# A change to a kernel

A Trainium2 kernel in Tile for eight cores. Each change is traced through the code before it is run; then its result is given, and at the end why.

## The inputs

From the reference program:

~~~python
kernel_name = 'mk_decoder_preln_d1_seqx_r4_b7de1d'
~~~

The reference program's inputs, by name, type and shape, before any split over the cores:

~~~text
x: bfloat16 [2, 512, 1024]
ctx_4096: bfloat16 [2, 1024, 1024]
L0_attn_W_in: bfloat16 [4096, 1024]
L0_attn_conv_w: bfloat16 [2048, 4]
L0_attn_conv_b: bfloat16 [2048]
L0_attn_Wx: bfloat16 [96, 2048]
L0_attn_dt_ln_w: bfloat16 [64]
L0_attn_b_ln_w: bfloat16 [16]
L0_attn_c_ln_w: bfloat16 [16]
L0_attn_Wdt: bfloat16 [2048, 64]
L0_attn_dt_bias: bfloat16 [2048]
L0_attn_A: bfloat16 [2048, 16]
L0_attn_D_param: bfloat16 [2048]
L0_attn_W_out: bfloat16 [1024, 2048]
L0_xattn_x1_scale: bfloat16 [1]
L0_xattn_x1_zp: bfloat16 [1]
L0_xattn_x2_scale: bfloat16 [1]
L0_xattn_x2_zp: bfloat16 [1]
L0_ffn_w_gate: bfloat16 [2752, 1024]
L0_ffn_w_up: bfloat16 [2752, 1024]
L0_ffn_w_down: bfloat16 [1024, 2752]
~~~

## The kernel

This version passes the check below.

~~~python
from contextlib import ExitStack
import concourse.bass as bass
import concourse.tile as tile
from concourse import mybir
from concourse.replica_groups import PhysicalAddress, logical_to_physical_core_id
from concourse.kernels.custom_comms.operand import get_peer_info
from concourse.dve_ops import TENSOR_TENSOR_REDUCE_ADD_MAX
BF = mybir.dt.bfloat16
F16 = mybir.dt.float16
F32 = mybir.dt.float32
U8 = mybir.dt.uint8
ALU = mybir.AluOpType
ACT = mybir.ActivationFunctionType
AX = mybir.AxisListType
ALL = [list(range(8))]
MAGIC = 1536.0
def input_shard_spec():
    q4 = ("core_b", "hbm")
    all8 = ("core_a", "core_b", "hbm")
    return {
        "x": ("core_a", None, None),
        "ctx_4096": ("core_a", None, None),
        "L0_attn_conv_w": (q4, None),
        "L0_attn_conv_b": (q4,),
        "L0_attn_Wx": (None, q4),
        "L0_attn_Wdt": (q4, None),
        "L0_attn_dt_bias": (q4,),
        "L0_attn_A": (q4, None),
        "L0_attn_D_param": (q4,),
        "L0_attn_W_out": (all8, None),
        "L0_ffn_w_gate": (all8, None),
        "L0_ffn_w_up": (all8, None),
        "L0_ffn_w_down": (all8, None),
    }
def peers(arm):
    rank = arm.logical % 8
    chip = [PhysicalAddress.from_phys(logical_to_physical_core_id(arm.logical - rank + r, arm.node_id_4), node_id=arm.node_id_4)
            for r in range(8)]
    return rank, chip, lambda a, b: get_peer_info(chip[a], chip[b]).peer_dma_mask
def to_rank0(tc, cc, sem, dst, src):
    for arm in tc.SwitchCoreId([mybir.EngineType.Pool], n=128):
        rank, chip, mask = peers(arm)
        cc.remote_dma(dst[:, rank], src, remote_sem=sem, pid=chip[0].pnc, routing_id=chip[0].rid, dma_engine_mask=mask(rank, 0))
        if rank == 0:
            cc.wait_inc(sem, sum(bin(mask(r, 0)).count("1") for r in range(8)), acquire=[dst])
def to_batch(tc, cc, sem, dst, src):
    for arm in tc.SwitchCoreId([mybir.EngineType.Pool], n=128):
        rank, chip, mask = peers(arm)
        group = range(rank - rank % 4, rank - rank % 4 + 4)
        for i in range(4):
            to = rank - rank % 4 + (rank + 1 + i) % 4
            cc.remote_dma(dst[:, rank % 4], src, remote_sem=sem, pid=chip[to].pnc, routing_id=chip[to].rid, dma_engine_mask=mask(rank, to))
        cc.wait_inc(sem, sum(bin(mask(r, rank)).count("1") for r in group), acquire=[dst])
def kernel(tc: tile.TileContext, ins: dict, outs: list) -> None:
    nc = tc.nc
    V, S, G, T = nc.vector, nc.scalar, nc.gpsimd, nc.tensor
    out = outs[0]
    pid = nc.partition_id()
    q = pid % 4
    b4 = (pid // 4) * 4
    es = ExitStack()
    P = es.enter_context(tc.sbuf_pool(name="P", bufs=1))
    X_es, O_es, SC_es, PRE_es = ExitStack(), ExitStack(), ExitStack(), ExitStack()
    XP = X_es.enter_context(tc.sbuf_pool(name="XP", bufs=1, side="right"))
    DR = es.enter_context(tc.tile_pool(name="DR", bufs=1, space=bass.MemoryType.DRAM))
    psY = es.enter_context(tc.psum_pool(name="psY", bufs=2))
    psT = es.enter_context(tc.psum_pool(name="psT", bufs=2))
    PSA_es, PSB_es = ExitStack(), ExitStack()
    psa = [PSA_es.enter_context(tc.psum_pool(name="psA", bufs=4))]
    def bank(shape=(128, 512), dt=F32):
        return psa[0].tile(list(shape), dt, name="bank")
    def ybank():
        return psY.tile([128, 512], F32, name="ybank")
    def tbank(dt=BF):
        return psT.tile([128, 1024], dt, name="tbank")
    def bcast(stream, dst, src, pattern="R p f -> S p R f", kind="repeat"):
        with tc.collective(replica_groups=ALL, shared_outs=[dst], sems=1, stream=stream) as cc:
            inc = cc.remote_dma_broadcast_einops(dst, src, remote_sem=cc.sems[0], **{kind: pattern})
            cc.wait_inc(cc.sems[0], inc, acquire=[dst])
    ident = P.tile([128, 128], BF, name="ident")
    ident16 = P.tile([128, 128], F16, name="ident16")
    ones = P.tile([128, 128], BF, name="ones")
    mhalf = P.tile([128, 8], F32, name="mhalf")
    nmagic = P.tile([128, 1], F32, name="nmagic")
    pmagic = P.tile([128, 1], F32, name="pmagic")
    qs_b = P.tile([128, 4], BF, name="qs_b")
    qs = P.tile([128, 4], F32, name="qs")
    qinv = P.tile([128, 4], F32, name="qinv")
    nzp = P.tile([128, 2], F32, name="nzp")
    s12 = P.tile([128, 1], F32, name="s12")
    s11 = P.tile([128, 1], F32, name="s11")
    A_sb = P.tile([128, 4, 16], F32, name="A_sb")
    vecs = P.tile([128, 12], F32, name="vecs")
    diagD = P.tile([128, 4, 128], BF, name="diagD")
    wdtT = P.tile([64, 4, 128], BF, name="wdtT")
    dtT = P.tile([64, 512], BF, name="dtT")
    bcn = P.tile([128, 4, 32], BF, name="bcn")
    CT = P.tile([16, 512], BF, name="CT")
    u = P.tile([128, 4, 512], BF, name="u")
    gate = P.tile([128, 4, 512], BF, name="gate")
    xo = P.tile([128, 1024], BF, name="xo")
    yrecv = [P.tile([128, 8, 128], BF, name=f"yrecv{c}") for c in range(4)]
    ys = [P.tile([128, 2, 512], BF, name=f"ys{i}") for i in range(2)]
    snds = {}
    def new_snd(tag):
        snds[tag] = P.tile([128, 2816], BF, name="snd_" + tag, tag="snd", bufs=2)
    ctxq = XP.tile([128, 8, 1024], BF, name="ctxq")
    V.memset(ones[:], 1.0)
    V.memset(mhalf[:], -0.5)
    for y in ys:
        V.memset(y[:], 0.0)
    V.memset(nmagic[:], -MAGIC)
    V.memset(pmagic[:], MAGIC)
    G.affine_select(out=ident[:], in_=ones[:], compare_op=ALU.is_equal, fill=0.0, base=0,
                    pattern=[[-1, 128]], channel_multiplier=1)
    S.preload_act_table_set("silu_and_others")
    PE_E, ACT_E, DVE_E, POOL_E, SP_E = (mybir.EngineType.PE, mybir.EngineType.Activation, mybir.EngineType.DVE,
                                        mybir.EngineType.Pool, mybir.EngineType.SP)
    def keep_warm(n, ps=None):
        ps = bank()[:] if ps is None else ps
        for _ in range(n):
            m = T.matmul(ps.rearrange("p (a t) -> p a t", a=4), ones[:], ones[:].unsqueeze(1).to_broadcast([128, 4, 128]), start=True, stop=True)
        return m
    RW_es, P2_es = ExitStack(), ExitStack()
    RW = RW_es.enter_context(tc.sbuf_pool(name="RW", bufs=1, side="right"))
    raw_g = RW.tile([128, 3, 1024], BF, name="raw_g", tag="gd", bufs=1)
    raw_u = RW.tile([128, 3, 1024], BF, name="raw_u")
    R2 = P2_es.enter_context(tc.sbuf_pool(name="PRE2", bufs=1, side="right"))
    xT = R2.tile([128, 8, 512], BF, name="xT")
    wTg = R2.tile([128, 4, 8, 128], BF, name="wTg")
    raw_o = R2.tile([128, 2048], BF, name="raw_o")
    craw67 = [R2.tile([128, 1024], BF, name=f"craw{k}") for k in (6, 7)]
    R = PRE_es.enter_context(tc.sbuf_pool(name="PRE", bufs=1))
    x_sb = R.tile([128, 4, 1024], BF, name="x_sb")
    xns = [R.tile([128, 1024], BF, name=f"xn{i}") for i in range(4)]
    dconv = R.tile([128, 2, 4, 128], BF, name="dconv")
    up = [R.tile([128, 516], BF, name=f"up{c}") for c in range(4)]
    wi = [R.tile([128, 1024], BF, name=f"wi{c}") for c in range(8)]
    wT = [R.tile([128, 8, 128], BF, name=f"wT{c}") for c in range(4)]
    craw = [R.tile([128, 1024], BF, name=f"craw{k}") for k in range(6)] + craw67
    acc = [R.tile([128, 512], F32, name=f"acc{c}") for c in range(2)]
    ms_all = tc.manual_schedule(engines={PE_E, ACT_E, DVE_E, POOL_E, SP_E})
    ms_all.__enter__()
    x, W_in, ctx = ins["x"], ins["L0_attn_W_in"], ins["ctx_4096"]
    def load_x(j):
        nc.sync.dma_start(out=x_sb[:, j, :], in_=x[0, j * 128:(j + 1) * 128, :])
    def load_wi(c):
        row = (c // 4) * 2048 + (c % 4) * 128
        nc.sync.dma_start(out=wi[c][:], in_=W_in[bass.ds(q * 512 + row, 128), :])
    def load_ctx(k):
        nc.sync.dma_start(out=craw[k][:], in_=ctx[0, k * 128:(k + 1) * 128, :])
    def load_gu(raw, nm):
        nc.sync.dma_start(out=raw[:, 0:2, :], in_=ins[nm][0:256, :].rearrange("(i p) k -> p i k", p=128))
        nc.sync.dma_start(out=raw[0:88, 2, :], in_=ins[nm][256:344, :])
    cw_b = R.tile([128, 4, 4], BF, name="cw_b")
    vec_b = R.tile([12, 128], BF, name="vec_b")
    wx_b = R.tile([96, 512], BF, name="wx_b")
    wdt_b = R.tile([128, 4, 64], BF, name="wdt_b")
    A_b = R.tile([128, 4, 16], BF, name="A_b")
    bcw_b = R.tile([128, 32], BF, name="bcw_b")
    dtw_b = R.tile([64, 1], BF, name="dtw_b")
    for j in range(3):
        load_x(j)
    load_wi(0)
    load_x(3)
    for c in range(1, 4):
        load_wi(c)
    nc.gpsimd.dma_start(out=cw_b[:], in_=ins["L0_attn_conv_w"].ap().rearrange("(c p) k -> p c k", p=128))
    nc.gpsimd.dma_start(out=vec_b[0:4, :], in_=ins["L0_attn_conv_b"].ap().rearrange("(c p) -> c p", p=128))
    nc.gpsimd.dma_start(out=vec_b[4:8, :], in_=ins["L0_attn_dt_bias"].ap().rearrange("(c p) -> c p", p=128))
    nc.gpsimd.dma_start(out=vec_b[8:12, :], in_=ins["L0_attn_D_param"].ap().rearrange("(c p) -> c p", p=128))
    for i, nm in enumerate(("x1_scale", "x1_zp", "x2_scale", "x2_zp")):
        nc.sync.dma_start(out=qs_b[:, i:i + 1], in_=ins["L0_xattn_" + nm][:].partition_broadcast(128))
    nc.sync.dma_start(out=wx_b[:], in_=ins["L0_attn_Wx"][:, :])
    load_ctx(0)
    load_gu(raw_g, "L0_ffn_w_gate")
    load_ctx(1)
    load_ctx(2)
    load_gu(raw_u, "L0_ffn_w_up")
    for c in range(4, 8):
        load_wi(c)
    load_ctx(3)
    load_ctx(4)
    nc.sync.dma_start(out=wdt_b[:], in_=ins["L0_attn_Wdt"].ap().rearrange("(c p) r -> p c r", p=128))
    nc.sync.dma_start(out=dtw_b[:], in_=ins["L0_attn_dt_ln_w"].ap().rearrange("(r o) -> r o", o=1))
    nc.sync.dma_start(out=bcw_b[:, 0:16], in_=ins["L0_attn_b_ln_w"][:].partition_broadcast(128))
    nc.sync.dma_start(out=bcw_b[:, 16:32], in_=ins["L0_attn_c_ln_w"][:].partition_broadcast(128))
    nc.sync.dma_start(out=A_b[:], in_=ins["L0_attn_A"].ap().rearrange("(c p) n -> p c n", p=128))
    load_ctx(5)
    def pow_rs(mv, pool, tag, s2=None):
        ve = pool.tile([128, 1], F32, name="ve" + tag)
        if s2 is None:
            V.tensor_scalar(ve[:], mv[:, 1:2], 1e-5, None, op0=ALU.add)
        else:
            V.tensor_scalar(ve[:], mv[:, 1:2], 1e-5, s2, op0=ALU.add, op1=ALU.mult)
        rs = pool.tile([128, 1], F32, name="rs" + tag)
        G.tensor_tensor(rs[:], ve[:], mhalf[:, 0:1], op=ALU.pow)
        return rs
    lst = [R.tile([128, 2, 6], F32, name=f"stx{j}") for j in range(4)]
    lmv = [R.tile([128, 2], F32, name=f"mvx{j}") for j in range(4)]
    lrs = [None] * 4
    a1 = R.tile([128, 4], F32, name="a1")
    def bn(j, i):
        V.bn_stats(lst[j][:, i, :], x_sb[:, j, i * 512:(i + 1) * 512])
    def fin(j):
        V.bn_aggr(lmv[j][:], lst[j][:])
        lrs[j] = pow_rs(lmv[j], R, f"x{j}")
    def norm_x(j):
        if j == 2:
            V.tensor_scalar(xns[j][:], x_sb[:, j, :], a1[:, 1:2], lrs[j][:], op0=ALU.add, op1=ALU.mult)
        else:
            V.tensor_scalar(xns[j][:], x_sb[:, j, :], lmv[j][:, 0:1], lrs[j][:], op0=ALU.subtract, op1=ALU.mult)
    def t_x(j, eng):
        pt = psY.tile([128, 1024], BF, name="ybank")
        for k in range(8):
            T.transpose(pt[:, k * 128:(k + 1) * 128], xns[j][:, k * 128:(k + 1) * 128], ident[:])
        return lambda: eng(xT[:, :, j * 128:(j + 1) * 128], pt[:].rearrange("p (k t) -> p k t", k=8))
    def t_wi(c, eng):
        pt = tbank()
        for k in range(8):
            T.transpose(pt[:, k * 128:(k + 1) * 128], wi[c][:, k * 128:(k + 1) * 128], ident[:])
        dst = wT[c][:] if c < 4 else wTg[:, c - 4, :, :]
        return lambda: eng(dst.rearrange("p k t -> p (k t)"), pt[:])
    pin = {}
    def inproj(c, hf):
        if hf == 0:
            pin[c] = bank()
        for k in range(8):
            T.matmul(pin[c][:, hf * 256:(hf + 1) * 256], wT[c][:, k, :], xT[:, k, hf * 256:(hf + 1) * 256],
                     start=(k == 0), stop=(k == 7))
    def evac_up(c, a=0, b=512):
        S.copy(up[c][:, 4 + a:4 + b], pin[c][:, a:b])
    def conv_s(c, a):
        S.activation(acc[c][:, a:a + 256], up[c][:, 1 + a:257 + a], ACT.Copy, scale=cw[:, c, 0:1])
    def conv_v(c, a, k):
        o = acc[c][:, a:a + 256]
        V.scalar_tensor_tensor(o, up[c][:, 1 + k + a:257 + k + a], cw[:, c, k:k + 1], o, op0=ALU.mult, op1=ALU.add)
    def absmax(am, i, p, w):
        V.tensor_reduce(am[0:w, i:i + 1], p, axis=AX.X, op=ALU.max, apply_absolute_value=True)
    def scale_fin(am, n, w, tag):
        if n > 1:
            V.tensor_reduce(am[0:w, n:n + 1], am[0:w, 0:n], axis=AX.X, op=ALU.max)
        a = am[0:w, n:n + 1] if n > 1 else am[0:w, 0:1]
        sw = RW.tile([128, 1], F32, name="sw" + tag)
        V.tensor_scalar(sw[0:w, :], a, 1.0 / 127.0, 1e-8, op0=ALU.mult, op1=ALU.max)
        iw = RW.tile([128, 1], F32, name="iw" + tag)
        V.reciprocal(iw[0:w, :], sw[0:w, :])
        return sw, iw
    GU = ((0, 128), (128, 128), (256, 88))
    DCH = ((0, 1024), (1024, 2048), (2048, 2752))
    am_g = [RW.tile([128, 1], F32, name=f"amg{i}") for i in range(3)]
    am_d = RW.tile([128, 8], F32, name="amd")
    scales = {}
    def absmax_gu(raw, am, i):
        absmax(am[i], 0, raw[0:GU[i][1], i, :], GU[i][1])
    t16 = {}
    am_at = (0, 4, 2)
    am_h = RW.tile([128, 6], F32, name="amh")
    G.memset(am_h[:], 0.0)
    def amu_half(i):
        V.tensor_reduce(am_h[:, i:i + 1], raw_u[:, i // 2, i % 2 * 512:i % 2 * 512 + 512], axis=AX.X, op=ALU.max,
                        apply_absolute_value=True)
    def amu2_half(i):
        V.tensor_reduce(am_h[0:88, 2 + i:3 + i], raw_u[0:88, 2, i * 512:i * 512 + 512], axis=AX.X, op=ALU.max,
                        apply_absolute_value=True)
    def amu1_half(i):
        V.tensor_reduce(am_h[:, 4 + i:5 + i], raw_u[:, 1, i * 512:i * 512 + 512], axis=AX.X, op=ALU.max,
                        apply_absolute_value=True)
    for c in range(4):
        V.memset(up[c][:, 0:4], 0.0)
    keep_warm(12)
    S.activation(xns[2][:], x_sb[:, 2, :], ACT.Copy, accum_out=a1[:, 0:1])
    bn(0, 0)
    bn(0, 1)
    fin(0)
    bn(1, 0)
    bn(1, 1)
    V.tensor_scalar(a1[:, 1:2], a1[:, 0:1], -1.0 / 1024, None, op0=ALU.mult)
    fin(1)
    cw = R.tile([128, 2, 4], F32, name="cw")
    V.tensor_copy(cw[:], cw_b[:, 0:2, :])
    S.activation(xns[2][:], x_sb[:, 2, :], ACT.Square, bias=a1[:, 1:2], accum_out=a1[:, 2:3])
    norm_x(0)
    norm_x(1)
    V.tensor_scalar(a1[:, 3:4], a1[:, 2:3], 1.0 / 1024, 1e-5, op0=ALU.mult, op1=ALU.add)
    lrs[2] = R.tile([128, 1], F32, name="rsx2")
    G.tensor_tensor(lrs[2][:], a1[:, 3:4], mhalf[:, 0:1], op=ALU.pow)
    t_wi(0, S.copy)()
    keep_warm(3)
    t_x(0, V.tensor_copy)()
    t_wi(1, S.copy)()
    t_x(1, V.tensor_copy)()
    t_wi(2, S.copy)()
    norm_x(2)
    bn(3, 0)
    bn(3, 1)
    fin(3)
    G.affine_select(out=dconv[:], in_=cw_b[:, 2:4, :].unsqueeze(3).to_broadcast([128, 2, 4, 128]),
                    compare_op=ALU.is_equal, fill=0.0, base=0, pattern=[[0, 2], [0, 4], [-1, 128]], channel_multiplier=1)
    inproj(0, 0)
    evac_up(0, 0, 256)
    conv_s(0, 0)
    ex2 = t_x(2, S.copy)
    V.tensor_copy(qs[:], qs_b[:])
    V.reciprocal(qinv[:], qs[:])
    ex2()
    norm_x(3)
    V.tensor_scalar(nzp[:, 0:1], qs[:, 1:2], -1.0, None, op0=ALU.mult)
    V.tensor_scalar(nzp[:, 1:2], qs[:, 3:4], -1.0, None, op0=ALU.mult)
    t_wi(3, S.copy)()
    inproj(1, 0)
    evac_up(1, 0, 256)
    conv_s(1, 0)
    wxT = R.tile([128, 4, 96], BF, name="wxT")
    pt = tbank()
    T.transpose(pt[:, 0:12], vec_b[:], ident[0:12, 0:12])
    for c in range(4):
        T.transpose(pt[:, 128 + c * 96:128 + (c + 1) * 96], wx_b[:, c * 128:(c + 1) * 128], ident[0:96, 0:96])
    S.copy(wxT[:].rearrange("p c t -> p (c t)"), pt[:, 128:512])
    def silu_u(c, a, b, src):
        S.activation(u[:, c, a:b], src[:, a:b], ACT.Silu, bias=vecs[:, c:c + 1])
    inproj(2, 0)
    conv_v(0, 0, 1)
    absmax_gu(raw_g, am_g, 0)
    V.tensor_copy(vecs[:], pt[:, 0:12])
    conv_v(0, 0, 2)
    t_x(3, S.copy)()
    conv_v(0, 0, 3)
    for k in (1, 2, 3):
        conv_v(1, 0, k)
    inproj(3, 0)
    inproj(0, 1)
    silu_u(0, 0, 256, acc[0][:])
    evac_up(0, 256, 512)
    conv_s(0, 256)
    inproj(1, 1)
    evac_up(1, 256, 512)
    conv_s(1, 256)
    silu_u(1, 0, 256, acc[1][:])
    V.tensor_mul(s12[:], qs[:, 0:1], qs[:, 2:3])
    V.tensor_mul(s11[:], qs[:, 0:1], qs[:, 0:1])
    is12 = P.tile([128, 1], F32, name="is12")
    V.reciprocal(is12[:], s12[:])
    def ctx_quant(k, both=True):
        q8 = R.tile([128, 1024], U8, name="q8c", bufs=2)
        G.tensor_scalar(q8[:], craw[k][:], qinv[:, 2:3], qs[:, 3:4], op0=ALU.mult, op1=ALU.add)
        def finish():
            G.tensor_scalar(ctxq[:, k, :], q8[:], 1.0, nzp[:, 1:2], op0=ALU.mult, op1=ALU.add)
        if both:
            finish()
        return finish
    def conv_pe(c):
        pc = ybank()
        for k in range(4):
            T.matmul(pc[:], dconv[:, c - 2, k, :], up[c][:, 1 + k:513 + k], start=(k == 0), stop=(k == 3))
        return pc
    def quant_g(i, stage):
        r0, w = GU[i]
        if stage == 0:
            scales["g", i] = scale_fin(am_g[i], 1, w, f"g{i}")
            return
        sw, iw = scales["g", i]
        if stage == 1:
            t16[i] = R.tile([128, 1024], F16, name="t16", bufs=2)
            V.tensor_scalar(t16[i][0:w, :], raw_g[0:w, i, :], iw[0:w, :], MAGIC, op0=ALU.mult, op1=ALU.add)
        else:
            V.tensor_scalar(raw_g[0:w, i, :], t16[i][0:w, :], MAGIC, sw[0:w, :], op0=ALU.subtract, op1=ALU.mult)
    absmax_gu(raw_g, am_g, 1)
    for c, k in ((0, 1), (0, 2), (0, 3), (1, 1), (1, 2), (1, 3)):
        conv_v(c, 256, k)
    ctx_quant(0)
    G.affine_select(out=diagD[:], in_=vecs[:, 8:12].unsqueeze(2).to_broadcast([128, 4, 128]),
                    compare_op=ALU.is_equal, fill=0.0, base=0, pattern=[[0, 4], [-1, 128]], channel_multiplier=1)
    for k in range(1, 4):
        ctx_quant(k)
    inproj(2, 1)
    evac_up(2)
    inproj(3, 1)
    evac_up(3)
    pc2 = conv_pe(2)
    pc3 = conv_pe(3)
    silu_u(0, 256, 512, acc[0][:])
    silu_u(2, 0, 512, pc2[:])
    silu_u(1, 256, 512, acc[1][:])
    silu_u(3, 0, 512, pc3[:])
    for i in range(2):
        amu_half(i)
    absmax_gu(raw_g, am_g, 2)
    pw = bank()
    def pw_mm(i, c):
        for j in range(4):
            T.matmul(pw[:, j * 96:(j + 1) * 96], u[:, c, j * 128:(j + 1) * 128], wxT[:, c, :],
                     start=(i == 0 and j == 0), stop=(i == 3 and j == 3))
    pw_mm(0, 0)
    eg = t_wi(4, S.copy)
    pw_mm(1, 2)
    pw_mm(2, 1)
    pw_mm(3, 3)
    eg()
    part = R.tile([128, 384], BF, name="part")
    V.tensor_copy(part[:], pw[:, 0:384])
    recv = R.tile([128, 4, 384], BF, name="recv")
    with tc.collective(replica_groups=ALL, shared_outs=[recv[:]], sems=1, stream="ssm") as cc:
        to_batch(tc, cc, cc.sems[0], recv[:], part[:])
    ctx_quant(4)
    finish_5 = ctx_quant(5, False)
    def gate_mm(c, ps, k0=0, k1=8):
        for k in range(k0, k1):
            T.matmul(ps[:], wTg[:, c, k, :], xT[:, k, :], start=(k == 0), stop=(k == 7))
    def gate_silu(c, ps):
        return S.activation(gate[:, c, :], ps[:], ACT.Silu)
    pg0 = bank()
    e5 = t_wi(5, S.copy)
    e5()
    e6 = t_wi(6, S.copy)
    gate_mm(0, pg0, 0, 4)
    e6()
    t_wi(7, S.copy)()
    py = [ybank(), None, None, None]
    T.matmul(py[0][:], diagD[:, 0, :], u[:, 0, :], start=True, stop=False)
    quant_g(0, 0)
    quant_g(1, 0)
    for i in range(2):
        quant_g(i, 1)
    nmsw = R.tile([128, 2], F32, name="nmsw")
    V.tensor_scalar(nmsw[:, 0:1], scales["g", 0][0][:], -MAGIC, None, op0=ALU.mult)
    quant_g(1, 2)
    amu1_half(0)
    amu1_half(1)
    amu2_half(0)
    amu = RW.tile([128, 9], F32, name="amu")
    def u_scales(i):
        if i == 0:
            V.tensor_reduce(amu[:, 0:3], am_h[:].rearrange("p (i k) -> p i k", k=2), axis=AX.X, op=ALU.max)
        elif i == 1:
            V.tensor_scalar(amu[:, 3:6], amu[:, 0:3], 1.0 / 127.0, 1e-8, op0=ALU.mult, op1=ALU.max)
        else:
            V.reciprocal(amu[:, 6:9], amu[:, 3:6])
            for b in range(3):
                k = am_at[b] // 2
                scales["u", b] = (amu[:, 3 + k:4 + k], amu[:, 6 + k:7 + k])
    def dequant_g(i):
        S.activation(raw_g[:, i, :], t16[i][:], ACT.Identity, bias=nmsw[:, i:i + 1], scale=scales["g", i][0][:])
    bcw = R2.tile([128, 32], F32, name="bcw")
    dtw = R.tile([64, 1], F32, name="dtw")
    V.tensor_copy(dtw[:], dtw_b[:])
    pss = bank()
    for r in range(4):
        T.matmul(pss[:, 0:384], ident[:], recv[:, r, :],
                 start=(r == 0), stop=(r == 3))
    pt = tbank()
    for c in range(4):
        T.transpose(pt[0:64, c * 128:(c + 1) * 128], wdt_b[:, c, :], ident[:])
    gate_mm(0, pg0, 4, 8)
    keep_warm(6)
    pss3 = pss[:, 0:384].rearrange("p (j f) -> p j f", j=4)
    sq = R2.tile([128, 4, 96], F32, name="sq")
    S.activation(sq[:].rearrange("p j f -> p (j f)"), pss[:, 0:384], ACT.Square)
    dequant_g(0)
    gate_silu(0, pg0)
    ms = R2.tile([128, 12], F32, name="ms")
    V.tensor_reduce(ms[:, 0:4], sq[:, :, 0:64], axis=AX.X, op=ALU.add)
    V.tensor_scalar(ms[:, 0:4], ms[:, 0:4], 1.0 / 64, 1e-6, op0=ALU.mult, op1=ALU.add)
    rss = R2.tile([128, 12], F32, name="rss")
    G.tensor_tensor(rss[:, 0:4], ms[:, 0:4], mhalf[:, 0:4], op=ALU.pow)
    V.tensor_reduce(ms[:, 4:12].rearrange("p (j h) -> p j h", j=4),
                    sq[:, :, 64:96].rearrange("p j (h n) -> p j h n", h=2), axis=AX.X, op=ALU.add)
    V.tensor_scalar(ms[:, 4:12], ms[:, 4:12], 1.0 / 16, 1e-6, op0=ALU.mult, op1=ALU.add)
    G.tensor_tensor(rss[:, 4:12], ms[:, 4:12], mhalf[:], op=ALU.pow)
    finish_5()
    V.tensor_scalar(wdtT[:].rearrange("p c t -> p (c t)"), pt[0:64, 0:512], dtw[:], None, op0=ALU.mult)
    quant_g(2, 0)
    V.tensor_copy(bcw[:], bcw_b[:])
    V.tensor_copy(ident16[:], ident[:])
    V.tensor_copy(A_sb[:], A_b[:])
    dtn = R2.tile([128, 4, 64], BF, name="dtn")
    V.tensor_tensor(dtn[:], pss3[:, :, 0:64], rss[:, 0:4].unsqueeze(2).to_broadcast([128, 4, 64]), op=ALU.mult)
    ptd = tbank()
    for j in range(4):
        T.transpose(ptd[0:64, j * 128:(j + 1) * 128], dtn[:, j, :], ident[:])
    keep_warm(2)
    quant_g(2, 1)
    V.tensor_copy(dtT[:], ptd[0:64, 0:512])
    quant_g(2, 2)
    PRE_es.close()
    WG = es.enter_context(tc.sbuf_pool(name="WG", bufs=1, reuse_waits="tile"))
    SC = SC_es.enter_context(tc.sbuf_pool(name="SC", bufs=1, reuse_waits="tile"))
    dB = SC.tile([128, 4, 16, 128], BF, name="dB")
    dl = [SC.tile([128, 512], F32, name=f"dl{c}") for c in range(4)]
    duT = [SC.tile([128, 4, 128], BF, name=f"duT{c}") for c in range(4)]
    Cb = SC.tile([128, 16, 512], BF, name="Cb")
    wg = WG.tile([128, 8, 8 * 344], BF, name="wg")
    def delta_mm(c, ps):
        T.matmul(ps[:], wdtT[:, c, :], dtT[:], start=True, stop=True)
        return ps
    def softplus(c, ps):
        S.activation(dl[c][:], ps[:], ACT.Softplus, bias=vecs[:, 4 + c:5 + c])
    def make_du(c, eng):
        du = u[:, 0, :]
        eng.tensor_tensor(du, dl[c][:], u[:, c, :], op=ALU.mult)
        return du
    def trans_du(c, du):
        pt = tbank()
        for j in range(4):
            T.transpose(pt[:, j * 128:(j + 1) * 128], du[:, j * 128:(j + 1) * 128], ident[:])
        return duT[c][:].rearrange("p j d -> p (j d)"), pt[:, 0:512]
    S.preload_act_table_set("softplus")
    softplus(0, delta_mm(0, psT.tile([128, 512], F32, name="tbank")))
    S.preload_act_table_set("exp_and_others")
    sc = R2.tile([128, 4, 2, 16], F32, name="sc")
    V.tensor_tensor(sc[:], rss[:, 4:12].rearrange("p (j h) -> p j h", j=4).unsqueeze(3).to_broadcast([128, 4, 2, 16]),
                    bcw[:].rearrange("p (h n) -> p h n", h=2).unsqueeze(1).to_broadcast([128, 4, 2, 16]), op=ALU.mult)
    V.tensor_tensor(bcn[:], pss3[:, :, 64:96], sc[:].rearrange("p j h n -> p j (h n)"), op=ALU.mult)
    ptc = tbank()
    for j in range(4):
        T.transpose(ptc[0:16, j * 128:(j + 1) * 128], bcn[:, j, 16:32], ident[:])
    def make_dB(n):
        G.affine_select(out=dB[:, :, n, :], in_=bcn[:, :, n:n + 1].to_broadcast([128, 4, 128]),
                        compare_op=ALU.is_equal, fill=0.0, base=0, pattern=[[0, 4], [-1, 128]], channel_multiplier=1)
    def dve_dB(n):
        V.tensor_tensor(dB[:, :, n, :], ident[:].unsqueeze(1).to_broadcast([128, 4, 128]),
                        bcn[:, :, n:n + 1].to_broadcast([128, 4, 128]), op=ALU.mult)
    dAs = [SC.tile([128, 2, 512], F32, name=f"dA{i}") for i in range(3)]
    for dA in dAs:
        G.memset(dA[:, :, 0:1], 0.0)
    for n in range(0, 9):
        make_dB(n)
    du0 = gate[:, 3, :]
    ptu = [tbank(), bank((128, 1024), BF)]
    for i, p in enumerate(ptu):
        k = 0
        V.tensor_tensor(du0[:, i * 256:(i + 1) * 256], dl[0][:, i * 256:(i + 1) * 256], u[:, 0, i * 256:(i + 1) * 256], op=ALU.mult)
        for j in (2 * i, 2 * i + 1):
            T.transpose(p[:, k + j % 2 * 128:k + (j % 2 + 1) * 128], du0[:, j * 128:(j + 1) * 128], ident[:])
    keep_warm(2, ybank()[:])
    V.tensor_copy(CT[:], ptc[0:16, 0:512])
    for i, p in enumerate(ptu):
        V.tensor_copy(duT[0][:, 2 * i:2 * i + 2, :].rearrange("p j d -> p (j d)"), p[:, 0:256])
    amu2_half(1)
    cdram = DR.tile([16, 512], BF, name="cdram")
    nc.sync.dma_start(out=cdram[:], in_=CT[:])
    for n0, n1 in ((2, 4), (4, 8), (8, 12), (12, 16)):
        nc.sync.dma_start(out=Cb[:, n0:n1, :], in_=cdram[n0:n1, :].partition_broadcast(128))
    nc.sync.dma_start(out=raw_o[:], in_=ins["L0_attn_W_out"][:, :])
    load_ctx(6)
    load_ctx(7)
    nc.sync.dma_start(out=xo[:], in_=x[0, bass.ds(q * 128, 128), :])
    ms_all.__exit__(None, None, None)
    hs = {}
    def exp_dA(c, n, dA, k):
        S.activation(dA[:, k, 1:512], dl[c][:, 1:512], ACT.Exp, scale=A_sb[:, c, n:n + 1])
    def step(c, n):
        apart = (c, n) == (0, 0)
        pbs, dA = [], [dAs[(c * 16 + n) // 2 % 3]] * 2
        if apart:
            dA[1] = dAs[2]
        h = SC.tile([128, 2, 512], BF, name=f"h{c}_{n}", tag="h", bufs=4)
        for k in range(2):
            if k == 0 or apart:
                pb = psB.tile([128, 2, 512], F32, name="pb")
                if (c, n) not in ((0, 0), (3, 12), (3, 14)):
                    for a in range(2):
                        T.matmul(pb[:, a, 0:256].rearrange("p (a t) -> p a t", a=2), ident[:], ones[:].unsqueeze(1).to_broadcast([128, 2, 128]), start=True, stop=True)
            pbs.append(pb)
            for j in range(4):
                T.matmul(pb[:, k, j * 128:(j + 1) * 128], duT[c][:, j, :], dB[:, j, n + k, :], start=True, stop=True)
            if (c, n) != (0, 2):
                exp_dA(c, n + k, dA[k], k)
            hs[c, n + k] = h, k
        if n == 0 and c:
            py[c] = ybank()
            T.matmul(py[c][:], diagD[:, c, :], u[:, c, :], start=True, stop=False)
        return pbs, dA, h
    def scan(pbs, dA, h, k=None):
        f = lambda t: t[:].rearrange("p a t -> p (a t)") if k is None else t[:, k, :]
        V.tensor_tensor_scan(f(h), f(dA[k or 0]), f(pbs[k or 0]), 0.0, op0=ALU.mult, op1=ALU.add)
    def times_c(c, n, eng, two=False):
        h, k = hs[c, n]
        h = h[:] if two else h[:, k, :]
        eng.tensor_tensor(h, h, Cb[:, n:n + 2, :] if two else Cb[:, n, :], op=ALU.mult)
    def add_y(c, n):
        h, k = hs[c, n]
        T.matmul(py[c][:], ident[:], h[:, k, :], start=False, stop=(n == 15))
    def finish_c(c):
        y = ys[c % 2]
        yv = y[:, bass.ds(pid // 4, 1), :].rearrange("p a t -> p (a t)")
        if c:
            last_y = V.scalar_tensor_tensor(yv, py[c][:], 0.5, gate[:, c, :], op0=ALU.mult, op1=ALU.mult)
        else:
            last_y = V.tensor_tensor(yv, py[c][:], gate[:, c, :], op=ALU.mult)
        return last_y
    def send_y(c):
        bcast("y", yrecv[c][:], ys[c % 2][:].rearrange("p a (s t) -> p (a s) t", s=4), "R p S f -> S p R f", "rearrange")
    gps = {}
    def gate_part(c, k0):
        if k0 == 0:
            gps[c] = ybank()
        gate_mm(c, gps[c], k0, k0 + 2)
    th = [R2.tile([128, 512], BF, name=f"th{i}") for i in range(2)]
    def gate_tanh(c):
        S.activation(th[c % 2][:], gps[c][:], ACT.Tanh, scale=0.5)
    def gate_fin(c):
        V.scalar_tensor_tensor(gate[:, c, :], th[c % 2][:], 1.0, gps[c][:], op0=ALU.add, op1=ALU.mult)
    dps = {}
    def deltas():
        for c in (1, 2):
            dps[c] = delta_mm(c, psT.tile([128, 512], F32, name="tbank"))
        dps[3] = delta_mm(3, ybank())
    def visit():
        S.preload_act_table_set("softplus")
        for c in range(1, 4):
            softplus(c, dps[c])
        S.preload_act_table_set("exp_and_others")
    q8w = RW.tile([128, 1024], mybir.dt.int8, name="q8w")
    raw_d = []
    def quant1(raw, w, kk, key):
        S.activation(q8w[0:w, 0:kk], raw, ACT.Copy, scale=scales[key][1][0:w, :])
    def quant2(raw, w, kk, key):
        S.activation(raw, q8w[0:w, 0:kk], ACT.Copy, scale=scales[key][0][0:w, :])
    def trans_gu(raw, tag, i):
        if i == 0:
            new_snd(tag)
        r0, w = GU[i]
        pt = tbank()
        for k in range(8):
            T.transpose(pt[:, k * 128:k * 128 + w], raw[0:w, i, k * 128:(k + 1) * 128], ident[0:w, 0:w])
        sv = snds[tag][:, 0:2752].rearrange("p (k o) -> p k o", k=8)
        return lambda: S.copy(sv[:, :, r0:r0 + w], pt[:].rearrange("p (k o) -> p k o", k=8)[:, :, 0:w])
    def trans_o(k0):
        if k0 == 0:
            new_snd("o")
        pt = tbank()
        for k in range(8):
            T.transpose(pt[:, k * 128:(k + 1) * 128], raw_o[:, (k0 + k) * 128:(k0 + k + 1) * 128], ident[:])
        return lambda: S.copy(snds["o"][:, k0 * 128:(k0 + 8) * 128], pt[:])
    q8r = R2.tile([128, 1024], U8, name="q8r")
    def ctx_a(k):
        S.activation(q8r[:], craw[k][:], ACT.Identity, bias=qs[:, 3:4], scale=qinv[:, 2:3])
    def ctx_b(k):
        S.activation(ctxq[:, k, :], q8r[:], ACT.Identity, bias=nzp[:, 1:2])
    def load_d():
        raw_d.append(RW.tile([128, 3072], BF, name="raw_d", tag="gd", bufs=1))
        nc.sync.dma_start(out=raw_d[0][:, 0:2752], in_=ins["L0_ffn_w_down"][:, :])
    def trans_d(k0):
        if k0 == 0:
            new_snd("d")
            G.memset(snds["d"][64:128, 21 * 128:22 * 128], 0.0)
        sd = snds["d"]
        pt = tbank()
        nk = min(8, 22 - k0)
        for k in range(nk):
            w = min(128, 2752 - (k0 + k) * 128)
            T.transpose(pt[0:w, k * 128:(k + 1) * 128], raw_d[0][:, (k0 + k) * 128:(k0 + k) * 128 + w], ident[:])
        if k0 + nk == 22:
            def evac():
                S.copy(sd[:, k0 * 128:21 * 128], pt[:, 0:(nk - 1) * 128])
                S.copy(sd[0:64, 21 * 128:22 * 128], pt[0:64, (nk - 1) * 128:nk * 128])
            return evac
        else:
            S.copy(sd[:, k0 * 128:(k0 + nk) * 128], pt[:, 0:nk * 128])
    holder = {}
    def open_out():
        P2_es.close()
        O = O_es.enter_context(tc.sbuf_pool(name="O", bufs=1, side="right", reuse_waits="tile"))
        holder["wout"] = O.tile([128, 8, 16, 128], BF, name="wout")
    def send_wout():
        wout_f = holder["wout"][:].rearrange("p r k o -> p r (k o)")
        if True:
            bcast("wo", wout_f, snds["o"][:, 0:2048])
    def send_wg():
        if True:
            bcast("wg", wg[:], snds["g"][:, 0:2752])
    po = []
    PO = ((0, 512), (512, 768), (768, 1024))
    def open_po():
        i = len(po)
        po.append((psY if i == 2 else psT).tile([128, 512], F32, name="ybank" if i == 2 else "tbank"))
        a, b = PO[i]
        T.matmul(po[i][:, 0:b - a], ident[:], xo[:, a:b], start=True, stop=False)
    def out_proj(c, i):
        a, b = PO[i]
        for s in range(4):
            T.matmul(po[i][:, 0:b - a].rearrange("p (r o) -> p r o", o=128),
                     yrecv[c][:, bass.ds(b4 + s, 1), :].rearrange("p a t -> p (a t)"),
                     holder["wout"][:, a // 128:b // 128, s * 4 + c, :], start=False, stop=(c == 3 and s == 3))
    dus = {}
    def du_a(c):
        dus[c] = make_du(c, G)
    def du_b(c):
        S.copy(*tds[c])
    tds = {}
    def du_t(c):
        tds[c] = trans_du(c, dus[c])
    later = {}
    def put(key, f):
        later[key] = f()
    def run(key):
        later.pop(key)()
    acts = {}
    def at(c, n, f, *a):
        acts.setdefault((c, n), []).append(lambda: f(*a))
    def quant_u(i, f):
        w = GU[i][1]
        f(raw_u[0:w, i, :], w, 1024, ("u", i))
    for i in range(3):
        at(0, 8 + 2 * i, u_scales, i)
    at(0, 6, deltas)
    at(0, 8, visit)
    at(0, 9, du_a, 1)
    at(0, 13, du_t, 1)
    at(0, 15, du_b, 1)
    for g, k in ((1, 1), (2, 10), (3, 25)):
        for i in range(4):
            at(*divmod(k + min(i, 2), 16), gate_part, g, 2 * i)
        at(*divmod(k + 3, 16), gate_tanh, g)
        at(*divmod(k + 4, 16), gate_fin, g)
    for i in range(3):
        at(0, 10 + 2 * i, put, f"g{i}", lambda i=i: trans_gu(raw_g, "g", i))
        at(*divmod(12 + 2 * i, 16), run, f"g{i}")
    at(1, 2, send_wg)
    at(1, 3, du_a, 2)
    at(1, 9, du_t, 2)
    at(1, 14, du_b, 2)
    for i in range(2):
        at(1, 3 + 2 * i, put, f"o{i}", lambda i=i: trans_o(8 * i))
        at(1, 5 + 2 * i, run, f"o{i}")
    at(1, 6, ctx_a, 6)
    at(1, 9, ctx_b, 6)
    at(1, 11, ctx_a, 7)
    at(1, 13, ctx_b, 7)
    at(2, 1, du_a, 3)
    at(2, 7, du_t, 3)
    at(2, 13, du_b, 3)
    at(2, 2, open_out)
    at(2, 4, send_wout)
    for i in range(3):
        k = 34 + 5 * i
        at(*divmod(k, 16), quant_u, i, quant1)
        at(*divmod(k + 2, 16), quant_u, i, quant2)
        at(*divmod(k + 5, 16), put, f"u{i}", lambda i=i: trans_gu(raw_u, "u", i))
        at(*divmod(k + 8, 16), run, f"u{i}")
    for n in (4, 5, 9):
        at(3, n, open_po)
    at(1, 10, load_d)
    for c, ns in enumerate(((7, 9, 10), (8, 11, 12), (13, 14, 15))):
        for i in range(3):
            at(3, ns[i], out_proj, c, i)
    for n in range(9, 16):
        at(0, n - 6, make_dB, n)
    on_dve = {(3, 13), (3, 15)}
    LAG = 6
    PSA_es.close()
    psB = PSB_es.enter_context(tc.psum_pool(name="psB", bufs=2))
    waiting = []
    def bc_c(n):
        pc = psT.tile([128, 512], F32, name="tbank")
        T.matmul(pc[:], ident[0:16, n:n + 1].to_broadcast([16, 128]), CT[:], start=True, stop=True)
        S.copy(Cb[:, n, :], pc[:])
    def dve_c():
        while waiting:
            times_c(*waiting.pop(0), V)
    with tc.manual_schedule(engines={PE_E, ACT_E, DVE_E, POOL_E}):
        for i in range(0, 64, 2):
            c, n = divmod(i, 16)
            t = step(c, n)
            if i == 0:
                bc_c(0)
                for k in range(2):
                    exp_dA(0, 2 + k, dAs[1], k)
                bc_c(1)
            for k in range(2):
                for f in acts.get((c, n + k), ()):
                    f()
            singles = i in (0, 62)
            pool_c = [k for k in range(2) if (c, n + k) not in on_dve]
            if singles:
                for k in range(2):
                    scan(*t, k)
                    if k in pool_c:
                        times_c(c, n + k, G)
                    dve_c()
                    if k not in pool_c:
                        waiting.append((c, n + k))
            else:
                scan(*t)
                if len(pool_c) == 2:
                    times_c(c, n, G, two=True)
                else:
                    for k in pool_c:
                        times_c(c, n + k, G)
                dve_c()
                waiting += [(c, n + k) for k in range(2) if k not in pool_c]
            for k in range(2):
                if i + k >= LAG:
                    add_y(*divmod(i + k - LAG, 16))
            if n == 4 and 0 < c < 4:
                finish_c(c - 1)
            if 0 < c < 4 and n == (0, 14, 14, 6)[c]:
                send_y(c - 1)
        dve_c()
        pw = psB.tile([128, 2, 512], F32, name="pb")
        for i in range(64, 64 + LAG):
            add_y(*divmod(i - LAG, 16))
            if i < 66:
                keep_warm(1, pw[:, 0, :])
        last_y = finish_c(3)
        send_y(3)
        keep_warm(7, pw[:, 0, :])
        S.preload_act_table_set("silu_and_others")
    PSB_es.close()
    psa[0] = es.enter_context(tc.psum_pool(name="psA2", bufs=4))
    SC_es.close()
    ms_post = tc.manual_schedule(engines={PE_E, ACT_E, DVE_E, POOL_E})
    ms_post.__enter__()
    def amd(i):
        absmax(am_d, i, raw_d[0][:, DCH[i][0]:DCH[i][1]], 128)
    with tc.issue_after(last_y.ins):
        for i in range(3):
            amd(i)
    for i in range(3):
        out_proj(3, i)
    keep_warm(12)
    WU = es.enter_context(tc.sbuf_pool(name="WU", bufs=1, reuse_waits="tile"))
    wu = WU.tile([128, 8, 2752], BF, name="wu", offset=0)
    bcast("wu", wu[:], snds["u"][:, 0:2752])
    Q = es.enter_context(tc.sbuf_pool(name="Q", bufs=1, reuse_waits="tile"))
    x1 = Q.tile([128, 1024], F32, name="x1")
    st = Q.tile([128, 3, 6], F32, name="st2")
    for i, p in enumerate((po[0][:], po[1][:, 0:256], po[2][:, 0:256])):
        V.bn_stats(st[:, i, :], p)
    mv = Q.tile([128, 2], F32, name="mv2")
    V.bn_aggr(mv[:], st[:])
    rs = pow_rs(mv, Q, "2", s11[:])
    nb2 = Q.tile([128, 2], F32, name="nb2")
    V.tensor_scalar(nb2[:, 1:2], mv[:, 0:1], -1.0, None, op0=ALU.mult)
    V.tensor_reduce(am_d[:, 3:4], am_d[:, 0:3], axis=AX.X, op=ALU.max)
    scales["d"] = scale_fin(am_d[:, 3:4], 1, 128, "d")
    V.tensor_scalar(nb2[:, 0:1], nb2[:, 1:2], rs[:], qs[:, 1:2], op0=ALU.mult, op1=ALU.add)
    xq8 = Q.tile([128, 1024], U8, name="xq8")
    xq = Q.tile([128, 1024], BF, name="xq", tag="xi")
    xqT = Q.tile([128, 1024], BF, name="xqT", tag="xT")
    def transposes(src, k0, n, dt, idt, pt):
        for k in range(n):
            T.transpose(pt[:, k * 128:(k + 1) * 128], src[:, (k0 + k) * 128:(k0 + k + 1) * 128], idt[:])
        return pt[:, 0:n * 128]
    def transpose_xq(a, b):
        return transposes(xq, a // 128, (b - a) // 128, BF, ident, bank((128, 1024), BF))
    def quant_xq(eng, a, b):
        src = po[max(a // 256 - 1, 0)][:, a % 512 if a < 512 else 0:][:, 0:b - a]
        if eng is V:
            V.tensor_scalar(xq8[:, a:b], src, rs[:], nb2[:, 0:1], op0=ALU.mult, op1=ALU.add)
            V.tensor_scalar(xq[:, a:b], xq8[:, a:b], qs[:, 1:2], None, op0=ALU.subtract)
        else:
            S.activation(xq8[:, a:b], src, ACT.Identity, bias=nb2[:, 0:1], scale=rs[:])
            S.activation(xq[:, a:b], xq8[:, a:b], ACT.Identity, bias=nzp[:, 0:1])
    pts = {}
    quarters = ((V, 0, 256), (S, 512, 768), (V, 256, 512), (S, 768, 1024))
    for eng, a, b in quarters:
        quant_xq(eng, a, b)
        if a < 768:
            pts[a] = transpose_xq(a, b)
    def evac_xq(eng, a, b):
        (V.tensor_copy if eng is V else S.copy)(xqT[:, a:b], pts[a])
    for i in range(3):
        evac_xq(*quarters[i])
    q8d = Q.tile([128, 1024], mybir.dt.int8, name="q8d")
    for a, b in DCH:
        G.tensor_scalar(q8d[:, 0:b - a], raw_d[0][:, a:b], scales["d"][1][:], 0.0, op0=ALU.mult, op1=ALU.add)
        G.tensor_scalar(raw_d[0][:, a:b], q8d[:, 0:b - a], scales["d"][0][:], 0.0, op0=ALU.mult, op1=ALU.add)
    def evac_magic(eng, dst, src):
        if eng is V:
            V.tensor_scalar(dst, src, MAGIC, None, op0=ALU.subtract)
        else:
            S.activation(dst, src, ACT.Identity, bias=nmagic[:])
    xx = Q.tile([128, 1028], F32, name="x2")
    junk = Q.tile([128, 256], F32, name="junk")
    halves = (xx[:, 0:512], xx[:, 512:1024])
    mm = Q.tile([128, 16], F32, name="mm")
    st = Q.tile([128, 21], F32, name="st3")
    for i in range(3):
        G.memset(st[:, 3 * i:3 * i + 1], 256.0)
    parts = ((0, 256), (256, 512), (512, 768), (768, 896), (896, 1024))
    xh = [halves[a // 512][:, a % 512:a % 512 + b - a] for a, b in parts]
    def add_x1(i, ps):
        a, b = parts[i]
        V.custom_op(TENSOR_TENSOR_REDUCE_ADD_MAX, out=xh[i], in0=ps[:, 0:b - a], in1=x1[:, a:b], s0=-3.0e38, s1=s12[:],
                    accum_out=mm[:, 8 + i:9 + i])
    def min_x2(i):
        V.tensor_reduce(xx[:, 1024 + i:1025 + i], xh[i], axis=AX.X, op=ALU.min)
    def act_stats(i):
        S.activation(junk[:], xh[i], ACT.Identity, scale=1.0 / 256, accum_out=st[:, 3 * i + 1:3 * i + 2])
        S.activation(junk[:], xh[i], ACT.Square, scale=-1.0, bias=st[:, 3 * i + 1:3 * i + 2], accum_out=st[:, 3 * i + 2:3 * i + 3])
    for i, (a, b) in enumerate(parts):
        ps = psY.tile([128, 512], F32, name="ybank") if i == 0 else bank()
        for j, k in enumerate((0, 1, 4, 5, 2, 3, 6, 7)):
            T.matmul(ps[:, 0:b - a], xqT[:, k * 128:(k + 1) * 128], ctxq[:, k, a:b], start=(j == 0), stop=(j == 7))
            if (i, j) == (0, 1):
                pts[768] = transpose_xq(768, 1024)
                evac_xq(*quarters[3])
                for (u0, u1), p in zip(PO, po):
                    S.activation(x1[:, u0:u1], p[:, 0:u1 - u0], ACT.Copy, scale=is12[:])
        add_x1(i, ps)
        if i < 3:
            act_stats(i)
            min_x2(i)
    for i in (3, 4):
        V.bn_stats(st[:, 6 * i - 9:6 * i - 3], xh[i])
    for k0 in (0, 8):
        trans_d(k0)
    late_d = trans_d(16)
    keep_warm(4)
    mv = Q.tile([128, 2], F32, name="mv3")
    V.bn_aggr(mv[:], st[:])
    V.tensor_reduce(mm[:, 3:4], mm[:, 8:13], axis=AX.X, op=ALU.max)
    ve = Q.tile([128, 1], F32, name="ve3")
    V.tensor_scalar(ve[:], mv[:, 1:2], 1e-5, 1e-16, op0=ALU.add, op1=ALU.mult)
    rs8 = Q.tile([128, 1], F32, name="rs3")
    G.tensor_tensor(rs8[:], ve[:], mhalf[:, 0:1], op=ALU.pow)
    V.tensor_tensor(mm[:, 5:6], mv[:, 0:1], mm[:, 3:4], op=ALU.subtract)
    c3 = Q.tile([128, 4], F32, name="c3")
    V.tensor_scalar(c3[:, 0:1], mv[:, 0:1], -1.0, None, op0=ALU.mult)
    V.tensor_scalar(mm[:, 5:6], mm[:, 5:6], -1e-30, None, op0=ALU.min)
    V.tensor_reduce(mm[:, 4:5], xx[:, 768:1027], axis=AX.X, op=ALU.min)
    O_es.close()
    RW_es.close()
    X_es.close()
    O2 = es.enter_context(tc.sbuf_pool(name="O2", bufs=1, side="right", reuse_waits="tile"))
    wd = O2.tile([128, 8, 22 * 128], BF, name="wd")
    V.tensor_scalar(mm[:, 6:7], mm[:, 4:5], mv[:, 0:1], mm[:, 5:6], op0=ALU.subtract, op1=ALU.min)
    ix = Q.tile([128, 1], F32, name="ix3")
    V.reciprocal(ix[:], mm[:, 6:7])
    a3 = Q.tile([128, 2], F32, name="a3")
    V.scalar_tensor_tensor(a3[:, 0:1], ix[:], -127.0, rs8[:], op0=ALU.mult, op1=ALU.min)
    V.tensor_scalar(a3[:, 1:2], c3[:, 0:1], a3[:, 0:1], MAGIC, op0=ALU.mult, op1=ALU.add)
    x16 = Q.tile([128, 1024], F16, name="x16")
    xiT = Q.tile([128, 1024], BF, name="xiT", tag="xT")
    x3 = ((V, 0, 256, halves[0][:, 0:256]), (V, 256, 512, halves[0][:, 256:512]), (S, 512, 1024, halves[1]))
    for eng, a, b, src in x3:
        if eng is V:
            V.tensor_scalar(x16[:, a:b], src, a3[:, 0:1], a3[:, 1:2], op0=ALU.mult, op1=ALU.add)
        else:
            S.activation(x16[:, a:b], src, ACT.Identity, bias=a3[:, 1:2], scale=a3[:, 0:1])
    for eng, a, b in ((V, 0, 256), (V, 256, 512), (S, 512, 768), (V, 768, 1024)):
        pt = bank((128, 1024), F16)
        evac_magic(eng, xiT[:, a:b], transposes(x16, a // 128, (b - a) // 128, F16, ident16, pt))
    late_d()
    bcast("wd", wd[:], snds["d"][:])
    sx = Q.tile([128, 1], F32, name="sx3")
    V.tensor_tensor(mm[:, 7:8], mm[:, 6:7], rs8[:], op=ALU.mult)
    V.tensor_scalar(sx[:], mm[:, 7:8], -1e-8 / 127.0, 1e-8, op0=ALU.mult, op1=ALU.max)
    h = O2.tile([128, 2752], BF, name="hh")
    hm = Q.tile([128, 9], F32, name="hm")
    for r in range(8):
        pg = bank()
        for k in range(8):
            T.matmul(pg[:, 0:344], xiT[:, k * 128:(k + 1) * 128], wg[:, r, k * 344:(k + 1) * 344], start=(k == 0), stop=(k == 7))
        sgm = Q.tile([128, 344], F32, name="sgm", bufs=2)
        S.activation(sgm[:], pg[:, 0:344], ACT.Silu, scale=sx[:])
        pieces = ((0, 192), (192, 344)) if r == 7 else ((0, 344),)
        def make_h(a, b):
            pu = bank()
            for k in range(8):
                T.matmul(pu[:, a:b], xiT[:, k * 128:(k + 1) * 128], wu[:, r, k * 344 + a:k * 344 + b], start=(k == 0), stop=(k == 7))
            V.scalar_tensor_tensor(h[:, r * 344 + a:r * 344 + b], pu[:, a:b], sx[:], sgm[:, a:b], op0=ALU.mult, op1=ALU.mult)
        def max_h(i):
            a, b = pieces[i]
            V.tensor_reduce(hm[:, r + i:r + i + 1], h[:, r * 344 + a:r * 344 + b], axis=AX.X, op=ALU.max, apply_absolute_value=True)
        for i, p in enumerate(pieces):
            make_h(*p)
            if i:
                max_h(i - 1)
        max_h(len(pieces) - 1)
    keep_warm(6)
    hmj = Q.tile([128, 9], F32, name="hmj")
    sh = Q.tile([128, 1], F32, name="sx4")
    V.tensor_scalar(hmj[:], hm[:], 1.0 / 127.0, 1e-8, op0=ALU.mult, op1=ALU.max, accum_out=sh[:])
    ih = Q.tile([128, 1], F32, name="ix4")
    V.reciprocal(ih[:], sh[:])
    h16 = O2.tile([128, 2816], F16, name="h16")
    G.memset(h16[:, 2752:2816], MAGIC)
    hT = O2.tile([128, 22 * 128], BF, name="hT")
    o = Q.tile([128, 1024], BF, name="o", tag="xi")
    of = out.rearrange("b t d -> (b t) d").rearrange("(r p) d -> p r d", p=128)
    def quant_h(eng, a, b):
        if eng is V:
            V.tensor_scalar(h16[:, a:b], h[:, a:b], ih[:], MAGIC, op0=ALU.mult, op1=ALU.add)
        else:
            S.activation(h16[:, a:b], h[:, a:b], ACT.Identity, bias=pmagic[:], scale=ih[:])
    HG = ((0, 2), (2, 6), (6, 10), (10, 14), (14, 18), (18, 22))
    def trans_h(i):
        k0, k1 = HG[i]
        p = transposes(h16, k0, k1 - k0, F16, ident16, tbank(F16))
        evac_magic(S if i in (2, 4) else V, hT[:, k0 * 128:k1 * 128], p)
    def down(ps, c0, w, ks):
        r0, n = c0 // 128, w // 128
        for k in ks:
            T.matmul(ps[:, 0:w].rearrange("p (r o) -> p r o", r=n), hT[:, k * 128:(k + 1) * 128],
                     wd[:, r0:r0 + n, k * 128:(k + 1) * 128], start=(k == 0), stop=(k == 21))
    ps0 = bank()
    for eng, a, b in ((V, 0, 256), (S, 1024, 2048), (V, 256, 1024)):
        quant_h(eng, a, b)
    trans_h(0)
    trans_h(1)
    quant_h(V, 2048, 2752)
    for i in range(6):
        down(ps0, 0, 256, range(*HG[i]))
        if i + 2 < 6:
            trans_h(i + 2)
    ms_post.__exit__(None, None, None)
    og = [t.rearrange("p (r o) -> p r o", r=8) for t in (
        u[:].rearrange("p c t -> p (c t)"), gate[:].rearrange("p c t -> p (c t)"), snds["u"][:, 0:2048], snds["d"][:, 0:2048])]
    with tc.collective(replica_groups=ALL, shared_outs=og, sems=5, stream="out") as cc:
        for f, (c0, w) in enumerate(((0, 256), (256, 256), (512, 256), (768, 128), (896, 128))):
            ps = ps0 if f == 0 else bank()
            if f:
                down(ps, c0, w, range(22))
            cs = slice(c0, c0 + w)
            V.scalar_tensor_tensor(o[:, cs], ps[:, 0:w], sh[:], halves[c0 // 512][:, c0 % 512:c0 % 512 + w], op0=ALU.mult, op1=ALU.add)
            oc = og[c0 // 256][:, :, c0 % 256:c0 % 256 + w]
            if f < 4:
                to_rank0(tc, cc, cc.sems[f], oc, o[:, cs])
            else:
                inc = cc.remote_dma_broadcast_einops(oc, o[:, cs], remote_sem=cc.sems[f], repeat="R p f -> S p R f")
                cc.wait_inc(cc.sems[f], inc, acquire=[oc])
            if f < 2:
                nc.scalar.dma_start(out=of[:, :, c0:c0 + w], in_=og[f])
    with tc.manual_schedule(engines={ACT_E}):
        S.copy(mm[:, 0:1], o[:, 1023:1024])
        nc.scalar.dma_start(out=of[:, :, 512:768], in_=og[2])
    nc.sync.dma_start(out=of[:, :, 768:1024], in_=og[3])
    es.close()
~~~

## The check

Each version is built for the chip and then run in the instruction-level simulator with its race detector on. The run must end, and the outputs must be finite and agree with the reference within bounds. A version can fail by a data race, a semaphore race, a deadlock, NaN or inf, wrong values, a read of memory that it has not written, or a refusal by the build. The simulator fills memory that was never written with NaN and refuses most reads of bytes that still belong to an earlier tile. Tile gives a tile its slot at its first write; tiles of one tag take their slots in the order in which the code first writes them, while other ready work may be reordered; a deadlock over slots is found when the kernel is built.

## Change 1, to the kernel above

~~~diff
--- before.py
+++ after.py
@@ -709,7 +709,7 @@
     at(0, 9, du_a, 1)
     at(0, 13, du_t, 1)
     at(0, 15, du_b, 1)
-    for g, k in ((1, 1), (2, 10), (3, 25)):
+    for g, k in ((1, 10), (2, 22), (3, 27)):
         for i in range(4):
             at(*divmod(k + min(i, 2), 16), gate_part, g, 2 * i)
         at(*divmod(k + 3, 16), gate_tanh, g)
@@ -764,10 +764,10 @@
             c, n = divmod(i, 16)
             t = step(c, n)
             if i == 0:
-                bc_c(0)
                 for k in range(2):
                     exp_dA(0, 2 + k, dAs[1], k)
-                bc_c(1)
+                for k in range(2):
+                    bc_c(k)
             for k in range(2):
                 for f in acts.get((c, n + k), ()):
                     f()
~~~

### Trace

1. Hunk one moves three gate groups: `((1, 1), (2, 10), (3, 25))` becomes `((1, 10), (2, 22), (3, 27))`. It touches the psY tag `ybank` (2 slots), `gps`, `th[c % 2]`, `gate[:, 1..3, :]`, and reads of `wTg` and `xT`. Hunk two puts both `exp_dA(0, 2 + k, dAs[1], k)` calls ahead of `bc_c(0)` and `bc_c(1)`; it touches the psT tag `tbank`, `Cb[:, 0..1, :]`, `dAs[1]`, and the ACT order.

2. Positions for hunk one, from `k + min(i, 2)`, `k + 3`, `k + 4`:
 - Gate 1: parts at 10, 11, 12, 12; tanh 13; fin 14.
 - Gate 2: parts at 22, 23, 24, 24; tanh 25; fin 26.
 - Gate 3: parts at 27, 28, 29, 29; tanh 30; fin 31.
 Each loop trip i runs the acts of n and then n+1, so i=26 runs `gate_fin(2)` before `gate_part(3, 0)`.

3. Do the two `ybank` slots suffice? `py[0]` holds slot A from before the loop. Slot B was last used by `keep_warm(2, ybank()[:])`, which only PE writes.
 - At (0,6) `dps[3] = delta_mm(3, ybank())` takes B; `visit` at (0,8) reads it.
 - Gate 1 at 10 takes B after that softplus, and `gate_fin(1)` at 14 is its last reader.
 - `py[1]` in step(1,0), i=16, takes B.
 This is the position gate 2 formerly held, with the same neighbours.

4. Gate 2 at 22 needs slot A, hence the end of `py[0]`. At i=20 the add loop runs `add_y(0,14)` and `add_y(0,15)`, because 20-6=14 and 21-6=15. Then `if n == 4 and 0 < c < 4: finish_c(c - 1)` reads `py[0]` on V. First writes therefore come in the order py0, dps3, gate1, py1, gate2, with the release of A written before i=22. With `py[1]` already holding slot B, a start at 20 or earlier would have waited on a reader written later on; 22 is one trip after it.

5. Could PE waiting at 22 close a cycle? PE waits for V's `finish_c(0)` of i=20. V reaches that after scan(20), whose matmuls are in step(1,4), already ahead on PE. `add_y(0,15)` needs `times_c(0,14,two)` on G from i=14, whose inputs are earlier scans. Nothing there needs PE work after 22.

6. Gate 3 at 27 takes A after `gate_fin(2)` at 26. That fin waits for `gate_tanh(2)` at 25 on ACT, which waits for the parts at 24; all are earlier on their queues. `py[2] = ybank()` in step(2,0), i=32, takes A after `gate_fin(3)` at 31, one trip earlier. That fin is issued before scan(30) and depends on the parts at 29 and tanh at 30. `py[1]` keeps B until `finish_c(1)` at i=36; `py[3]` at 48 then takes B. `finish_c(2)` at i=52 frees A before the third `open_po` at (3,9)=57. No slot is asked for ahead of its release.

7. Are gate values ready and the tables right? `finish_c(1)` at 36 reads gate 1 from fin 14; `finish_c(2)` at 52 reads fin 26; `finish_c(3)` reads fin 31. `du0 = gate[:, 3, :]` had its transposes before the loop, so overwriting it at 31 is a tracked late write. `th[1]` is used by gate 1 (13, 14) and gate 3 (30, 31), far apart. `visit` ends with `S.preload_act_table_set("exp_and_others")`, and the page on activation LUTs in the Trainium skill puts tanh in that set; every tanh now follows the visit.

8. Does any read outlive its pool? `xT`, `wTg` and `th` live in PRE2, closed by `open_out` at (2,2)=34. The last `xT` read is at 29 and the last `th` read at 31, three positions before the close.

9. Accumulation: each gate has its own bank; `start=(k == 0)` falls only in part 0 and `stop=(k == 7)` in the last. Other groups between the parts write other tiles, so bits of that bank are not cleared midway.

10. Hunk two. ACT now runs the exps of n=0, 1, 2, 3, then the two `Cb` copies. `dAs[1]` has only the memset of column 0 before it, and step(0,0) uses `dAs[0]` and `dAs[2]`; step(0,2) still skips its exps. The `Cb[:, 0]` reader `times_c(0, 0, G)` comes after both `bc_c` calls in the code, so its wait still has a writer.

11. psT in hunk two: the two `pc` tiles follow `ptc` and `ptu[0]`, which V empties before the loop with the copies to `CT` and `duT[0]`. Then `deltas` at 6 takes two `tbank` slots after the `Cb` copies. PE issues the two broadcasts consecutively into two slots; neither waits for anything later.

12. Weighing: no fault emerged. The riskiest new access is `gate_part(2, 0)` at 22 taking the bank of `py[0]`; it is closed by `finish_c(c - 1)` at i=20. The forecast is that the version passes, with timing the main thing altered.

Verdict before the run: it passes the check (chance of passing: 93 in 100).

### Result

The version passed the check.

## Why change 1 passed

A near version deadlocked:

~~~text
concourse.bass_interp.DeadlockException: Deadlock detected!
Tile ybank_1662 (needed by I-1663, InstMatmult from kernel.py::409) is waiting for a slot of tag 'ybank' (without tag= or offset=, a tile's tag is its name) of pool 'psY' (bufs=2); all of that tag's slots are held by ybank_1251, ybank_1641.
If the tiles on a line above must be live at the same time, raise bufs= for their tag or give some of them another tag.
Core 0, ins I-1664, InstMatmult from kernel.py::409 deadlocked waiting for instruction I-1663, InstMatmult from kernel.py::409 to start in instruction I-1664
[cut]
~~~

From that version to this one:

~~~diff
--- before.py
+++ after.py
@@ -710,5 +710,5 @@
     at(0, 13, du_t, 1)
     at(0, 15, du_b, 1)
-    for g, k in ((1, 10), (2, 18), (3, 25)):
+    for g, k in ((1, 10), (2, 22), (3, 27)):
         for i in range(4):
             at(*divmod(k + min(i, 2), 16), gate_part, g, 2 * i)
~~~

The tight place is tag `ybank` of `psY`, which has two slots. `py[0]` holds one slot until `finish_c(0)`, which runs at i=20 through `if n == 4 and 0 < c < 4:`, after that trip's acts. `py[1] = ybank()` in `step(1, 0)` takes the other at i=16. A further tile can therefore be written only from trip 22, and `(2, 22)` puts `gate_part(2, 0)` exactly there.

The near version had `(2, 18)`. At trip 18 both slots are held, so the first gate 2 matmul waits. Behind it on PE's fixed order stand `add_y(0, 12)` to `add_y(0, 15)`, issued in trips 18 and 20, which `finish_c(0)` needs. PE thus waits on its own later work. The message names a wanted `ybank_1662` with `ybank_1251` and `ybank_1641` as holders: likely gate 2, `py[0]` and `py[1]`. The rule comes from the code's order and the message.

`(3, 27)` follows: `gate_fin(2)` at 26 frees the slot, and `gate_fin(3)` at 31 frees it again before `py[2]` at 32. In the original kernel gate 2 at 10 ended at 14, before `py[1]`, and gate 3 began at 25, after `finish_c(0)`.

The trace in hindsight. The forecast was right. Step 4 decided it: it placed `finish_c(0)` at i=20, counted `add_y(0,14)` and `add_y(0,15)` there, and said that a start at 20 or earlier would wait on a reader written later. The near version's start at 18 bears that out. Step 5 showed that the new wait at 22 closes no cycle, and step 6 followed the slots through gate 3, `py[2]` at 32, `py[3]` at 48 and the third `open_po` at 57. No step rested on left-out lines. The result settles the doubts over slots, and over the `bc_c` order, for the simulator; a chip run was not run.

To carry over. When a helper that allocates from a two-slot PSUM tag moves within a hand-ordered schedule, list the live holders at its new trip and check that the last reader of the freed tile, and the same-engine writes that reader needs, are issued before it.
